# A change to a kernel

A Trainium2 kernel in raw Bass. Each change is traced through the code before it is run; then its result is given, and at the end why.

## The inputs

From the reference program:

~~~python
kernel_name = 'mk_adaln_d4_jaxref_r8_67c218'
~~~

The reference program's inputs, by name, type and shape:

~~~text
L0_attn_u: float32 [1, 2048, 128]
L0_attn_W_in: float32 [128, 2320]
L0_attn_conv_w: float32 [256, 4]
L0_attn_conv_b: float32 [256]
L0_attn_delta_param: float32 [16]
L0_attn_W_gate: float32 [128, 256]
L0_attn_norm_w: float32 [256]
L0_attn_W_out: float32 [256, 128]
L0_ffn_Wg: float32 [8, 128]
L0_ffn_W1: float32 [8, 512, 128]
L0_ffn_b1: float32 [8, 512]
L0_ffn_W2: float32 [8, 128, 512]
L0_ffn_b2: float32 [8, 128]
L0_c: float32 [1, 128]
L0_wmod: float32 [128, 768]
L1_attn_W_write: float32 [128, 128]
L1_attn_W_read: float32 [128, 128]
L1_attn_decay: float32 []
L1_attn_log_alpha: float32 []
L1_ffn_ln_g: float32 [128]
L1_ffn_ln_b: float32 [128]
L1_ffn_bn_g: float32 [128]
L1_ffn_bn_b: float32 [128]
L1_ffn_bn_mean: float32 [128]
L1_ffn_bn_var: float32 [128]
L1_ffn_Wr: float32 [128, 8]
L1_ffn_br: float32 [8]
L1_ffn_W_down: float32 [8, 128, 64]
L1_ffn_b_down: float32 [8, 64]
L1_ffn_W_up: float32 [8, 64, 128]
L1_ffn_b_up: float32 [8, 128]
L1_c: float32 [1, 128]
L1_wmod: float32 [128, 768]
L2_attn_Wq: float32 [8, 128, 128]
L2_attn_bq: float32 [8, 128]
L2_attn_Wk: float32 [8, 128, 128]
L2_attn_bk: float32 [8, 128]
L2_attn_Wv: float32 [8, 128, 128]
L2_attn_bv: float32 [8, 128]
L2_attn_Wo: float32 [8, 128, 128]
L2_attn_bo: float32 [8, 128]
L2_attn_ln1_s: float32 [8, 128]
L2_attn_ln1_b: float32 [8, 128]
L2_attn_Wf1: float32 [8, 128, 512]
L2_attn_bf1: float32 [8, 512]
L2_attn_Wf2: float32 [8, 512, 128]
L2_attn_bf2: float32 [8, 128]
L2_attn_ln2_s: float32 [8, 128]
L2_attn_ln2_b: float32 [8, 128]
L2_ffn_w_gate: float32 [352, 128]
L2_ffn_w_up: float32 [352, 128]
L2_ffn_w_down: float32 [128, 352]
L2_c: float32 [1, 128]
L2_wmod: float32 [128, 768]
L3_attn_W_in: float32 [128, 256]
L3_attn_W_xproj: float32 [128, 128]
L3_attn_W_dt: float32 [64, 128]
L3_attn_b_dt: float32 [128]
L3_attn_W_out: float32 [128, 128]
L3_attn_b_out: float32 [128]
L3_attn_W_res: float32 [128, 32]
L3_attn_A_log: float32 [16]
L3_ffn_gate_w: float32 [16, 128]
L3_ffn_gate_bias: float32 [16]
L3_ffn_Wg: float32 [16, 64, 128]
L3_ffn_Wu: float32 [16, 64, 128]
L3_ffn_Wd: float32 [16, 128, 64]
L3_ffn_Ws_g: float32 [128, 128]
L3_ffn_Ws_u: float32 [128, 128]
L3_ffn_Ws_d: float32 [128, 128]
L3_c: float32 [1, 128]
L3_wmod: float32 [128, 768]
~~~

## The kernel

This version passes the check below. Parts that the changes do not touch are left out, as marked.

~~~python
from contextlib import ExitStack
import numpy as np
import concourse.bass as bass
from concourse import mybir
P = 128
T = 2048
CH = 512
NCH = T // CH
NT = T // P
ALU = mybir.AluOpType
ACT = mybir.ActivationFunctionType
F32 = mybir.dt.float32
AX_X = mybir.AxisListType.X
AX_XY = mybir.AxisListType.XY
class Stage:
# ... lines 16 to 20 left out
    def __exit__(self, *exc):
        if exc[0] is None:
            self.zero_semaphores()
        return self.ctx.__exit__(*exc)
    def sb(self, name, *shape):
        return self.ctx.enter_context(self.nc.sbuf_tensor(f"{self.name}_{name}", list(shape), F32))
    def ps(self, name, *shape):
        return self.ctx.enter_context(self.nc.psum_tensor(f"{self.name}_{name}", list(shape), F32))
    def sem(self, name):
        s = self.ctx.enter_context(self.nc.semaphore(f"{self.name}_{name}"))
        self.sems.append(s)
        return s
    def zero_semaphores(self):
        for s in self.sems:
            self.nc.sync.sem_clear(s)
        self.nc.all_engine_barrier()
class Chain:
    def __init__(self, eng, sem):
        self.eng, self.sem, self.n = eng, sem, 0
    def link(self, ins):
        self.n += 1
        ins.then_inc(self.sem, 1)
        self.eng.wait_ge(self.sem, self.n)
def ch(j):
    return slice(j * CH, (j + 1) * CH)
def over(ap, n, axis=1):
    shape = list(ap.shape)
    return ap.unsqueeze(axis).broadcast_to(shape[:axis] + [n] + shape[axis:])
COLS = {"-1": -1.0, "1e-8": 1e-8, "1e-10": 1e-10, "ln_eps": 1e-5, "l2_eps": 1e-6, "rms_eps": 1.1920928955078125e-07,
        "one": 1.0}
def constant_parts():
    i = np.arange(P)
    row = lambda v: np.broadcast_to(np.asarray(v, np.float32), (P, len(v)))
# ... lines 54 to 61 left out
    lags = np.concatenate([np.maximum(i[None, :] - 1 - i[:, None], 0), np.broadcast_to(i, (P, P)),
                           (P - 1 - i)[:, None]], 1)
    return {
        "mean": np.full((P, P), 1.0 / P),
# ... lines 66 to 73 left out
        "eps32": row([1e-10] * 16 + [0.0] * 16),
        "h0": row(np.concatenate([0.01 * np.cos(phase), 0.01 * np.sin(phase)])),
        "cols": row(list(COLS.values())),
    }
class Constants:
    def __init__(self, tile):
        self.part, at = {}, 0
        for name, part in constant_parts().items():
            width = part.shape[1]
# ... lines 83 to 88 stand in the diff
    def col(self, name):
        k = list(COLS).index(name)
        return self.part["cols"][:, k:k + 1]
def load(nc, pairs, name):
    with Stage(nc, name) as st:
        loaded = st.sem("loaded")
        with nc.Block() as block:
            @block.sync
            def _(sp):
                for to, src in pairs[0::2]:
                    sp.dma_start(to, src).then_inc(loaded, 16)
                sp.wait_ge(loaded, 16 * len(pairs))
            @block.scalar
            def _(act):
                for to, src in pairs[1::2]:
                    act.dma_start(to, src).then_inc(loaded, 16)
def stage_modulation(nc, c, conds, wmods, mod):
    with Stage(nc, "mod") as st:
# ... lines 107 to 113 left out
        loaded, silu, done, step = st.sem("loaded"), st.sem("silu"), st.sem("done"), st.sem("step")
        with nc.Block() as block:
            @block.sync
            def _(sp):
                for layer in range(4):
                    sp.dma_start(cond[:, layer:layer + 1], conds[layer].rearrange("a d -> d a")).then_inc(loaded, 16)
                for layer in range(4):
                    sp.dma_start(w[:, layer], wmods[layer]).then_inc(loaded, 16)
            @block.scalar
            def _(act):
                act.wait_ge(loaded, 16 * 8)
                nc.scalar.activation(ex[:], cond[:], ACT.Exp, scale=-1.0).then_inc(silu, 1)
            @block.vector
            def _(dve):
# ... lines 128 to 130 left out
                chain.link(nc.vector.reciprocal(ex[:], ex[:]))
# ... lines 132 to 144 left out
            def _(pe):
                pe.wait_ge(silu, 2)
                for layer in range(4):
                    for k in range(6):
                        last = nc.tensor.matmul(ps[:, layer * 6 + k:layer * 6 + k + 1], w[:, layer, k * P:(k + 1) * P],
                                                act_c[:, layer:layer + 1], start=True, stop=True)
                last.then_inc(done, 1)
def stage_norm(nc, c, name, x, out, gain, shift, eps):
    with Stage(nc, name) as st:
        sq = st.sb("sq", P, T)
        var, root, r2, ve, rstd = [st.sb(n, P, NT) for n in "var root r2 ve rstd".split()]
        mean = [st.ps(f"mean{j}", P, CH) for j in range(NCH)]
        p_var = st.ps("p_var", P, NT)
        p_r = [st.ps(f"p_r{b}", P, CH) for b in range(3)]
        mean_done, centered, squared, var_done, var_read, log_done, root_done, step, rstd_done, spread, scaled = [
            st.sem(n) for n in ("mean_done centered squared var_done var_read log_done root_done step rstd_done "
                                "spread scaled").split()]
        with nc.Block() as block:
            @block.tensor
            def _(pe):
                for j in range(NCH):
                    nc.tensor.matmul(mean[j][:], c.mean, x[:, ch(j)], start=True, stop=True).then_inc(mean_done, 1)
                for t in range(NT):
                    if t % 4 == 0:
                        pe.wait_ge(squared, t // 4 + 1)
                    last = nc.tensor.matmul(p_var[:, t:t + 1], sq[:, t * P:(t + 1) * P], c.mean[:, 0:1], start=True, stop=True)
                last.then_inc(var_done, 1)
                pe.wait_ge(rstd_done, 1)
                for t in range(NT):
# ... lines 174 to 176 left out
                    last = nc.tensor.matmul(p_r[j % 3][:, (t % 4) * P:(t % 4 + 1) * P], rstd[:, t:t + 1].broadcast_to([P, P]),
# ... lines 178 to 181 left out
            def _(act):
                nc.scalar.preload_act_table_set("natural_log_exp_and_others")
                for j in range(NCH):
                    act.wait_ge(centered, j + 1)
                    nc.scalar.activation(sq[:, ch(j)], out[:, ch(j)], ACT.Square).then_inc(squared, 1)
                act.wait_ge(var_read, 1)
                nc.scalar.activation(root[:], var[:], ACT.Ln).then_inc(log_done, 1)
                act.wait_ge(log_done, 1)
                nc.scalar.activation(root[:], root[:], ACT.Exp, scale=-0.5).then_inc(root_done, 1)
            @block.vector
            def _(dve):
                chain = Chain(dve, step)
                for j in range(NCH):
                    dve.wait_ge(mean_done, j + 1)
                    nc.vector.tensor_tensor(out[:, ch(j)], x[:, ch(j)], mean[j][:], ALU.subtract).then_inc(centered, 1)
# ... lines 197 to 209 left out
DS = 64
DH = 16
def stage_conv(nc, c, h, w_x, conv_w, conv_b, xc):
    with Stage(nc, "conv") as st:
# ... lines 214 to 216 left out
        zeroed, projected, copied, step, summed = [st.sem(n) for n in "zeroed projected copied step summed".split()]
        with nc.Block() as block:
            @block.tensor
            def _(pe):
                for k in range(2):
                    for j in range(NCH):
                        nc.tensor.matmul(ps[k * NCH + j][:], w_x[:, k * P:(k + 1) * P], h[:, ch(j)],
                                         start=True, stop=True).then_inc(projected, 1)
# ... lines 225 to 255 left out
def stage_ssm(nc, c, x, h, xc, w_b, w_c, w_dt, w_gate, w_out, delta, gate):
    with Stage(nc, "ssm") as st:
# ... lines 258 to 278 left out
            def _(act):
                nc.scalar.preload_act_table_set("natural_log_exp_and_others")
            @block.vector
            def _(dve):
                nc.vector.memset(state[:], 0.0).then_inc(start, 1)
# ... lines 284 to 292 left out
        with nc.Fori(0, NT) as i:
# ... lines 294 to 359 left out
            with ExitStack() as banks, nc.Block() as block:
# ... lines 361 to 365 left out
                def _(pe):
# ... lines 367 to 374 left out
                    for q in range(4):
# ... lines 376 to 384 left out
                        for r in range(4):
                            hd = head_at(q, r)
                            rows = slice((hd % 2) * DS, (hd % 2 + 1) * DS)
# ... lines 388 to 485 left out
def layer0_mixer(nc, c, a, mod, x, h):
    m = mod[:, 0]
    stage_norm(nc, c, "n0a", x, h, m[:, 1:2], m[:, 0:1], 1e-5)
    with Stage(nc, "l0a") as st:
        w_in = st.sb("w_in", P, 2320)
# ... lines 491 to 504 left out
            def _(dve):
                for k in range(2):
                    nc.vector.tensor_scalar(w_out[:, k], w_out[:, k], norm_w[:, k:k + 1], None, ALU.mult)
# ... lines 508 to 525 left out
def flat(ap):
    return ap.rearrange("p a b -> p (a b)")
# ... lines 528 to 547 left out
            def _(act):
                act_program(act)
# ... lines 550 to 558 left out
def weights_top2(nc, st, c, logits, cw):
    code, hot1, hot2, left = [st.sb(k, P, NT, 8) for k in "code hot1 hot2 left".split()]
    m1, m2, place, e2, den = [st.sb(k, P, NT) for k in "m1 m2 place e2 den".split()]
# ... lines 562 to 579 left out
def stage_experts_gelu(nc, c, x, h, cwt, w1, b1, w2, b2, gate):
    E, K = 8, 4
    units = [(e, k) for e in range(E) for k in range(K)]
    with Stage(nc, "eg") as st:
# ... lines 584 to 589 left out
        with nc.Fori(0, NCH) as j:
            tok = bass.ds(j * CH, CH)
            with nc.Block() as block:
# ... lines 593 to 614 left out
                def _(act):
                    for u, (e, k) in enumerate(units):
                        act.wait_ge(hidden, u + 1)
                        if u >= 2:
                            act.wait_ge(scaled, u - 1)
                        nc.scalar.activation(act_out[u % 2][:], p_h[u % 3][:], ACT.Gelu,
                                             bias=b1[:, e, k:k + 1]).then_inc(activated, 1)
# ... lines 622 to 644 left out
    bias = st.bias
# ... lines 646 to 688 left out
        p_g, p_u = [[st.ps(f"p_{n}{b}", P, CH) for b in range(2)] for n in "gu"]
# ... lines 690 to 716 left out
                def _(act):
                    for u in range(U):
                        act.wait_ge(gates, u + 1)
                        if u >= 2:
                            act.wait_ge(gated, u - 1)
                        nc.scalar.activation(sg[u % 2][:], p_g[u % 2][:], ACT.Silu).then_inc(activated, 1)
# ... lines 723 to 757 left out
def layer3_experts(nc, c, a, mod, x, h):
    m = mod[:, 3]
    stage_norm(nc, c, "n3b", x, h, m[:, 4:5], m[:, 3:4], 1e-5)
    with Stage(nc, "l3f") as st:
# ... lines 762 to 764 left out
        bias = st.sb("bias", P, 16)
# ... lines 766 to 775 left out
def stage_memory(nc, c, x, hp, w_write, w_read, decay, log_alpha, gate):
    with Stage(nc, "mem") as st:
# ... lines 778 to 783 left out
        alpha, alpha_inv = st.sb("alpha", P, 1), st.sb("alpha_inv", P, 1)
        memory = st.sb("memory", P, P)
        rt, wt, wtok, v, vg, rg, sc, reads, tmp = [st.sb(n, P, P) for n in "rt wt wtok v vg rg sc reads tmp".split()]
# ... lines 787 to 790 left out
            def _(act):
                nc.scalar.activation(alpha[:], log_alpha, ACT.Sigmoid)
                nc.scalar.activation(alpha_inv[:], log_alpha, ACT.Sigmoid, scale=-1.0)
                nc.scalar.activation(powers[:, 0:1], decay, ACT.Sigmoid).then_inc(gamma_made, 1)
# ... lines 795 to 834 left out
                def _(act):
                    nc.scalar.activation(wt[:], hp[:, tok], ACT.Copy).then_inc(taken, 1)
                    act.wait_ge(projected, 2)
                    nc.scalar.activation(wtok[:], p_wt[:], ACT.Copy).then_inc(turned_read, 1)
                    act.wait_ge(read_done, 1)
                    nc.scalar.activation(reads[:], p_r[:], ACT.Copy).then_inc(reads_copied, 1)
# ... lines 841 to 952 left out
            def _(dve):
                nc.vector.memset(hp[:, 0:1], 0.0)
        stage_norm(nc, c, "n1a", x, hp[:, 1:T + 1], m[:, 1:2], m[:, 0:1], 1e-5)
        stage_memory(nc, c, x, hp, w_write[:], w_read[:], decay[:], log_alpha[:], m[:, 2:3])
def layer1_adapter(nc, c, a, mod, x, h):
    m = mod[:, 1]
    stage_norm(nc, c, "n1b", x, h, m[:, 4:5], m[:, 3:4], 1e-5)
    with Stage(nc, "l1f") as st:
# ... lines 961 to 964 left out
        pairs = [(tile[:], a[f"L1_ffn_{n}"].partition_broadcast(P) if n == "br" else a[f"L1_ffn_{n}"])
# ... lines 966 to 969 left out
FF = 4
BLOCK_COLS = {"Wq": 128, "Wk": 128, "Wv": 128, "Wo": 128, "Wf1": 512, "Wf2": 512, "bq": 1, "bk": 1, "bv": 1, "bo": 1,
              "ln1_s": 1, "ln1_b": 1, "bf1": 4, "bf2": 1, "ln2_s": 1, "ln2_b": 1}
def stage_linear_attention(nc, c, cur, w):
    with Stage(nc, "la") as st:
# ... lines 975 to 987 left out
        with nc.Block() as block:
            @block.tensor
            def _(pe):
                for j in range(NCH):
                    for n, (bank, name) in enumerate(((p_k, "Wk"), (p_q, "Wq"), (p_v, "Wv"))):
                        before, kind = divmod(3 * j + n - 8, 3)
# ... lines 994 to 1060 left out
def stage_feed_forward(nc, c, cur, w):
    units = [(j, k) for j in range(NCH) for k in range(FF)]
    with Stage(nc, "ff") as st:
# ... lines 1064 to 1068 left out
        with nc.Block() as block:
# ... lines 1070 to 1088 left out
            def _(act):
# ... lines 1090 to 1094 left out
                for u, (j, k) in enumerate(units):
# ... lines 1096 to 1098 left out
                    nc.scalar.activation(hid[u % 3][:], p_h[u % 3][:], ACT.Gelu_apprx_tanh,
                                         bias=w["bf1"][:, k:k + 1]).then_inc(activated, 1)
# ... lines 1101 to 1104 left out
            def _(dve):
                for j in range(NCH):
                    dve.wait_ge(out_done, j + 1)
                    dve.wait_ge(summed, FF * (j + 1))
                    nc.vector.tensor_tensor(cur[:, ch(j)], cur[:, ch(j)], out[j % 2][:], ALU.add).then_inc(added, 1)
# ... lines 1110 to 1112 left out
        def _(dve):
            for j in range(NCH):
                nc.vector.scalar_tensor_tensor(out=x[:, ch(j)], in0=y[:, ch(j)], scalar=gate, in1=x[:, ch(j)],
                                               op0=ALU.mult, op1=ALU.add)
# ... lines 1117 to 1153 left out
def stage_quantize_weights(nc, c, raw_gu, raw_d, wq_gu, wq_d):
    with Stage(nc, "qw") as st:
        N = 8 * P
        mag, q, pick, sign = [st.sb(n, P, N) for n in "mag q pick sign".split()]
        scale, inv = st.sb("scale", P, 64), st.sb("inv", P, 64)
# ... lines 1159 to 1162 left out
            def _(act):
                nc.scalar.activation(sign[0:IP, 0:N], raw_gu, ACT.Sign).then_inc(signed, 1)
                act.wait_ge(quantized, 1)
                nc.scalar.activation(sign[:, 0:INTER], raw_d, ACT.Sign).then_inc(signed, 1)
# ... lines 1167 to 1192 left out
def stage_fp4_mlp(nc, c, x, h, wq_gu, wq_d, gate):
    G = 4
    with Stage(nc, "fp4") as st:
        ht, mag, q, pick, sign = [st.sb(n, P, G * P) for n in "ht mag q pick sign".split()]
        scale, inv = st.sb("scale", P, 32), st.sb("inv", P, 32)
# ... lines 1198 to 1204 left out
        step, sliced, turned, copied, signed, quantized, q_turned, q_copied = [st.sem(n) for n in (
            "step sliced turned copied signed quantized q_turned q_copied").split()]
        proj_g, proj_u, silu_done, hid_made, hsigned, hquantized, h_turned, h_copied, out_done = [st.sem(n) for n in (
            "proj_g proj_u silu_done hid_made hsigned hquantized h_turned h_copied out_done").split()]
        with nc.Fori(0, NCH) as j:
            tok = bass.ds(j * CH, CH)
            with ExitStack() as banks, nc.Block() as block:
                p_t = banks.enter_context(nc.psum_tensor("fp4_p_t", [P, G, P], F32))
                p_q = banks.enter_context(nc.psum_tensor("fp4_p_q", [P, G, P], F32))
                p_g, p_u = [[banks.enter_context(nc.psum_tensor(f"fp4_p_{n}{b}", [P, CH], F32)) for b in range(2)]
                            for n in "gu"]
# ... lines 1216 to 1242 left out
                def _(dve):
# ... lines 1244 to 1249 left out
                    quantize(nc, chain, ht[:], mag[:], q[:], pick[:], scale[:], inv[:], sign[:], P, 32).then_inc(quantized, 1)
# ... lines 1251 to 1261 left out
            with ExitStack() as banks, nc.Block() as block:
# ... lines 1263 to 1284 left out
            st.zero_semaphores()
def layer2_fp4(nc, c, a, mod, x, h):
    m = mod[:, 2]
    stage_norm(nc, c, "n2b", x, h, m[:, 4:5], m[:, 3:4], 1e-5)
    with Stage(nc, "l2f") as st:
        raw_gu, raw_d = st.sb("raw_gu", IP, 8, P), st.sb("raw_d", P, INTER)
        wq_gu, wq_d = st.sb("wq_gu", P, 2 * INTER), st.sb("wq_d", IP, IK, P)
        load(nc, [(raw_gu[:, 0:4], a["L2_ffn_w_gate"].rearrange("(k p) n -> p k n", p=IP)),
                  (raw_gu[:, 4:8], a["L2_ffn_w_up"].rearrange("(k p) n -> p k n", p=IP)),
                  (raw_d[:], a["L2_ffn_w_down"])], "l2f_load")
        stage_quantize_weights(nc, c, raw_gu[:].rearrange("p k n -> p (k n)"), raw_d[:], wq_gu[:], wq_d[:])
# ... lines 1296 to 1325 stand in the diff
        rv, e2s = to_dve3[:, 0:SN], to_dve3[:, SN:2 * SN]
# ... lines 1327 to 1354 stand in the diff
        def times_c(b, k):
            return nc.vector.tensor_tensor(prod[:, quarter(k)], rows[b][:, quarter(k), 3, :],
# ... lines 1357 to 1363 stand in the diff
                load_rows(sp, 0, 0)
            @block.scalar
            def _(act):
                nc.scalar.preload_act_table_set("natural_log_exp_and_others")
                act.wait_ge(dt_a, 2)
                nc.scalar.activation(expo[:], expo[:], ACT.Exp).then_inc(alpha, 1)
                act.wait_ge(alpha, 1)
                for n in range(2):
                    for k in range(2):
                        make_am(0, n, k).then_inc(am_made, 1)
            @block.vector
            def _(dve):
                for k in range(2):
# ... lines 1377 to 1387 stand in the diff
                nc.vector.memset(rec[:], 1.01).then_inc(begun, 1)
# ... lines 1389 to 1560 stand in the diff
        low = [st.sb(f"low{b}", 64, CH) for b in range(2)]
        sp_in, sp_a = st.sb("sp_in", P, T), st.sb("sp_a", P, T)
        z, z2 = st.sb("z", P, T), st.sb("z2", P, T)
        rbc = st.sb("rbc", P, NT, 128)
        sq = st.sb("sq", P, NT, 32)
        n2 = st.sb("n2", P, NT, 16)
        zero = st.sb("zero", SC, 128)
        (projected, silu_done, low_done, low_copied, dt_done, in_ready, abs_ready, exp_done, rbc_done,
         rbc_read, step, n2_ready, ln_ready, rn_ready, zeroed, rows_ready, stored) = [st.sem(n) for n in (
             "projected silu_done low_done low_copied dt_done in_ready abs_ready exp_done rbc_done "
             "rbc_read step n2_ready ln_ready rn_ready zeroed rows_ready stored").split()]
        with ExitStack() as banks, nc.Block() as block:
            p_p = [banks.enter_context(nc.psum_tensor(f"ri_p{b}", [P, CH], F32)) for b in range(8)]
            @block.tensor
            def _(pe):
                for k in range(2):
                    for j in range(NCH):
                        nc.tensor.matmul(p_p[k * NCH + j][:], w_in[:, k * P:(k + 1) * P], h[:, ch(j)],
                                         start=True, stop=True).then_inc(projected, 1)
            @block.scalar
            def _(act):
                for k, to in enumerate((x_in, sz)):
                    for j in range(NCH):
                        act.wait_ge(projected, k * NCH + j + 1)
                        nc.scalar.activation(to[:, ch(j)], p_p[k * NCH + j][:], ACT.Silu)
        with ExitStack() as banks, nc.Block() as block:
# ... lines 1587 to 1607 left out
            def _(act):
# ... lines 1609 to 1614 left out
                for j in range(NCH):
                    act.wait_ge(abs_ready, j + 1)
                    nc.scalar.activation(sp_a[:, ch(j)], sp_a[:, ch(j)], ACT.Exp, scale=-1.0).then_inc(exp_done, 1)
                act.wait_ge(n2_ready, 1)
                nc.scalar.activation(n2[:], n2[:], ACT.Ln).then_inc(ln_ready, 1)
                act.wait_ge(ln_ready, 1)
                nc.scalar.activation(n2[:], n2[:], ACT.Exp, scale=-0.5).then_inc(rn_ready, 1)
            @block.vector
            def _(dve):
                chain = Chain(dve, step)
                nc.vector.memset(zero[:], 0.0).then_inc(zeroed, 1)
                nc.vector.memset(dt_sb[:, T:T + SC], 0.0)
                nc.vector.memset(dtx[:, T:T + SC], 0.0)
# ... lines 1628 to 1638 left out
                chain.link(nc.vector.tensor_tensor(res, res, over(c.eps32, NT), ALU.add))
# ... lines 1640 to 1644 left out
                chain.link(nc.vector.reciprocal(z[:], z[:]))
# ... lines 1646 to 1658 left out
                for k in range(2):
                    half = rbc[:, :, 16 * k:16 * k + 16]
# ... lines 1661 to 1663 left out
            def _(sp):
                rows = tab.rearrange("t k n -> t (k n)")
                sp.wait_ge(zeroed, 1)
                sp.dma_start(rows[T:T + SC, :], zero[:]).then_inc(stored, 16)
                sp.wait_ge(rows_ready, 2)
                sp.dma_start(rows[0:T, :].rearrange("(i p) n -> p i n", p=P), rbc[:]).then_inc(stored, 16)
                sp.wait_ge(stored, 32)
# ... lines 1671 to 1687 left out
            def _(pe):
                for j in range(NCH):
                    pe.wait_ge(gated, j + 1)
                    nc.tensor.matmul(p_o[j][:], w_out, yz[:, ch(j)], start=True, stop=True).then_inc(out_done, 1)
def layer3_resonance(nc, c, a, mod, x, h):
    m = mod[:, 3]
    stage_norm(nc, c, "n3a", x, h, m[:, 1:2], m[:, 0:1], 1e-5)
    with Stage(nc, "l3a") as st:
        w_in, w_rbc = st.sb("w_in", P, 2 * P), st.sb("w_rbc", P, 128)
# ... lines 1697 to 1702 left out
        dt_sb, dtx = st.sb("dt", P, T + SC), st.sb("dtx", P, T + SC)
        y = st.sb("y", P, SC + T)
        tab = nc.dram_tensor("recurrence_rows", [T + SC, 4, 32], F32, kind="Internal").ap()
# ... lines 1706 to 1711 left out
            def _(act):
                nc.scalar.activation(a_neg[:], a_neg[:], ACT.Exp).then_inc(a_exp, 1)
            @block.vector
            def _(dve):
                nc.vector.tensor_scalar(w_rbc[:, 64:80], w_rbc[:, 64:80], -1.0, None, ALU.mult)
                dve.wait_ge(a_exp, 1)
                nc.vector.tensor_scalar(a_neg[:], a_neg[:], -1.0, None, ALU.mult)
# ... lines 1719 to 1738 left out
            def _(sp):
                sp.dma_start(a["out"], x[:]).then_inc(stored, 16)
                sp.wait_ge(stored, 16)
# ... lines 1742 to 1798 left out
~~~

## The check

Each version is built for the chip and then run in the instruction-level simulator with its race detector on. The run must end, and the outputs must be finite and agree with the reference within bounds. A version can fail by a data race, a semaphore race, a deadlock, NaN or inf, wrong values, a read of memory that it has not written, or a refusal by the build. The simulator fills memory that was never written with NaN and refuses most reads of bytes that still belong to an earlier tile.

## Change 1, to the kernel above

~~~diff
--- before.py
+++ after.py
@@ -83,6 +83,7 @@
             self.part[name] = tile[:, at:at + width]
             at += width
         q = self.part
+        self.square = tile[:, 0:4 * P]
         self.mean, self.ident, self.upto, self.before, self.bits = (q[n] for n in "mean ident upto before bits".split())
         self.head, self.sel8 = q["head"], q["sel8"]
         self.sel_pair, self.rank, self.eps32, self.h0 = (q[n] for n in "sel_pair rank eps32 h0".split())
@@ -1296,30 +1297,29 @@
         stage_fp4_mlp(nc, c, x, h, wq_gu, wq_d, m[:, 5:6])
 SN = 16
 SC = 32
-NB = 8
+NCHUNK = T // SC
 AT_EXP = 13
-MADE_AHEAD = 8
+MADE_AHEAD = 10
+FILLERS = 3
 def stage_scan(nc, c, dt_sb, dtx, y_out, tab, a_neg):
     with Stage(nc, "scan") as st:
         rows = [st.sb(f"rows{b}", P, SC, 4, 32) for b in range(2)]
-        drive = [st.sb(f"drive{b}", P, SC, 2, 32, 2) for b in range(2)]
+        drive = [st.sb(f"drive{b}", P, SC, 2, 32) for b in range(2)]
         expo = st.sb("expo", P, SC, SN)
         am = [st.sb(f"am{b}", P, SC, 2, SN) for b in range(2)]
         hist = [st.sb(f"hist{b}", P, SC, 2, SN) for b in range(2)]
         prod = st.sb("prod", P, SC, 32)
         rec, t2, den = [st.sb(n, P, SN) for n in "rec t2 den".split()]
-        v, csq, xam, cdot, units, gsq, ug = [st.sb(n, P, 2, SN) for n in "v csq xam cdot units gsq ug".split()]
-        un, g = [st.sb(n, P, 2, SN, 2) for n in "un g".split()]
+        v, vsq, csq, xam, cdot, un, gu, g, ug = [st.sb(n, P, 2, SN) for n in "v vsq csq xam cdot un gu g ug".split()]
         eps64 = st.sb("eps64", P, 2, 32)
-        vm = st.sb("vm", P, 2, 2, SN)
-        dots = st.sb("dots", P, 2, 2, SN)
+        vm, dots, units = [st.sb(n, P, 2, 2, SN) for n in "vm dots units".split()]
         power = st.sb("power", P, 2, SN, 2)
-        pairs = st.sb("pairs", P, 64)
+        pairs = st.sb("pairs", P, 2, 64)
         carr = [st.ps(f"carr{b}", P, 512) for b in range(2)]
         to_act, to_act2, in_act, to_dve, to_dve2, to_dve3 = [
             st.ps(n, P, 512) for n in "to_act to_act2 in_act to_dve to_dve2 to_dve3".split()]
         c2, w, s_floor = to_act[:, 0:SN], to_act[:, 32:64], to_act[:, 64:96]
-        v2, g2 = to_act2[:, 0:SN], to_act2[:, SN:2 * SN]
+        v2, s_dir = to_act2[:, 0:SN], to_act2[:, 32:64]
         lm1, lm2, lv, lc, lg, lgd, smag = (in_act[:, k * SN:(k + 1) * SN] for k in range(7))
         zrc, mag = to_dve[:, 0:32], to_dve[:, 32:48]
         lmag, rg = to_dve2[:, 0:SN], to_dve2[:, SN:2 * SN]
@@ -1327,28 +1327,28 @@
         odd = lambda tile: tile.rearrange("p (n k) -> p n k", k=2)[:, :, 1]
         flat = lambda t: t[:].rearrange("p c n -> p (c n)")
         (rows_in, dt_a, alpha, am_made, drive_made, y_prod, y_sum, begun, h_ready, carrier, t2_ready, lm1_ready,
-         lv_ready, lm2_ready, rv_ready, lmag_ready, csq_ready, lc_ready, rc_ready, mag_ready, lg_ready, lgd_ready,
-         smag_ready, rg_ready, e2s_ready, v_ready, v2_ready, vm_ready, dots_ready, al_ready, xam_ready, c2_ready,
-         cdot_ready, units_ready, cross_ready, w_terms, w_ready, un_ready, p_ready, s_ready, g_ready, gsq_ready, g2_ready,
-         ug_ready, den_ready, rec_ready, mag_twice, zeroed) = [st.sem(n) for n in (
+         lm2_ready, lmag_ready, lv_ready, rv_ready, csq_ready, lc_ready, w_in, mag_ready, lg_ready, lgd_ready,
+         smag_ready, rg_ready, e2s_ready, v_ready, vsq_ready, v2_ready, vm_ready, dots_ready, al_ready, xam_ready,
+         c2_ready, cdot_ready, w_ready, units_ready, un_ready, cross_ready, p_ready, s_ready, gu_ready, g_ready,
+         ug_ready, den_ready, rec_ready, zeroed) = [st.sem(n) for n in (
              "rows_in dt_a alpha am_made drive_made y_prod y_sum begun h_ready carrier t2_ready lm1_ready "
-             "lv_ready lm2_ready rv_ready lmag_ready csq_ready lc_ready rc_ready mag_ready lg_ready lgd_ready "
-             "smag_ready rg_ready e2s_ready v_ready v2_ready vm_ready dots_ready al_ready xam_ready c2_ready "
-             "cdot_ready units_ready cross_ready w_terms w_ready un_ready p_ready s_ready g_ready gsq_ready g2_ready "
-             "ug_ready den_ready rec_ready mag_twice zeroed").split()]
+             "lm2_ready lmag_ready lv_ready rv_ready csq_ready lc_ready w_in mag_ready lg_ready lgd_ready "
+             "smag_ready rg_ready e2s_ready v_ready vsq_ready v2_ready vm_ready dots_ready al_ready xam_ready "
+             "c2_ready cdot_ready w_ready units_ready un_ready cross_ready p_ready s_ready gu_ready g_ready "
+             "ug_ready den_ready rec_ready zeroed").split()]
         def load_rows(sp, t0, b):
-            sp.dma_start(rows[b][:], tab[bass.ds(t0, SC), :, :].partition_broadcast(P)).then_inc(rows_in, 16)
+            sp.dma_start(rows[b][:], tab[t0:t0 + SC, :, :].partition_broadcast(P)).then_inc(rows_in, 16)
         quarter = lambda k: slice(k * (SC // 4), (k + 1) * (SC // 4))
         half = lambda k: slice(k * (SC // 2), (k + 1) * (SC // 2))
         def dt_times_a(t0, k):
             n = SC // 2
             return nc.vector.tensor_tensor(
-                expo[:, half(k)], dt_sb[:, bass.ds(t0 + k * n, n)].unsqueeze(2).broadcast_to([P, n, SN]),
+                expo[:, half(k)], dt_sb[:, t0 + k * n:t0 + (k + 1) * n].unsqueeze(2).broadcast_to([P, n, SN]),
                 over(a_neg[:], n), ALU.mult)
         def make_drive(t0, b, r):
             return nc.vector.scalar_tensor_tensor(
-                out=drive[b][:, r].rearrange("p k n j -> p (k n) j")[:, :, 1], in0=rows[b][:, r, 1:3].rearrange("p k n -> p (k n)"),
-                scalar=dtx[:, bass.ds(t0 + r, 1)], in1=eps64[:].rearrange("p k n -> p (k n)"), op0=ALU.mult, op1=ALU.add)
+                out=drive[b][:, r].rearrange("p k n -> p (k n)"), in0=rows[b][:, r, 1:3].rearrange("p k n -> p (k n)"),
+                scalar=dtx[:, t0 + r:t0 + r + 1], in1=eps64[:].rearrange("p k n -> p (k n)"), op0=ALU.mult, op1=ALU.add)
         def make_am(b, n, k):
             scale, bias = ((-0.25, 1.25), (-1.0, 1.0))[n]
             return nc.scalar.activation(am[b][:, half(k), n], expo[:, half(k)], ACT.Copy, scale=scale, bias=bias)
@@ -1357,7 +1357,7 @@
                                            hist[b][:, quarter(k)].rearrange("p t c n -> p t (c n)"), ALU.mult)
         def sum_y(t0, k):
             q = SC // 4
-            return nc.vector.tensor_reduce(y_out[:, bass.ds(t0 + k * q, q)], prod[:, quarter(k)], AX_X, ALU.add)
+            return nc.vector.tensor_reduce(y_out[:, t0 + k * q:t0 + (k + 1) * q], prod[:, quarter(k)], AX_X, ALU.add)
         with nc.Block() as block:
             @block.sync
             def _(sp):
@@ -1377,11 +1377,8 @@
                     dt_times_a(0, k).then_inc(dt_a, 1)
                 nc.vector.memset(zrc, 0.0).then_inc(begun, 1)
                 nc.vector.memset(pairs[:], 0.0).then_inc(begun, 1)
-                nc.vector.memset(un[:], 0.0).then_inc(begun, 1)
-                for b in range(2):
-                    nc.vector.memset(drive[b][:], 0.0).then_inc(begun, 1)
                 nc.vector.memset(eps64[:], 0.0).then_inc(begun, 1)
-                dve.wait_ge(begun, 6)
+                dve.wait_ge(begun, 3)
                 nc.vector.tensor_copy(eps64[:, 0], c.eps32).then_inc(begun, 1)
                 nc.vector.tensor_copy(eps64[:, 1, SN:2 * SN], c.eps32[:, 0:SN]).then_inc(begun, 1)
                 nc.vector.memset(rows[1][:], 0.0).then_inc(begun, 1)
@@ -1389,172 +1386,161 @@
                 nc.vector.memset(hist[1][:], 0.0).then_inc(zeroed, 1)
                 dve.wait_ge(zeroed, 1)
                 nc.vector.tensor_copy(hist[1][:, SC - 1].rearrange("p c n -> p (c n)"), c.h0).then_inc(begun, 1)
-                dve.wait_ge(begun, 11)
+                dve.wait_ge(begun, 8)
                 dve.wait_ge(rows_in, 16)
                 for r in range(SC):
                     make_drive(0, 0, r).then_inc(drive_made, 1)
         st.zero_semaphores()
-        with nc.Fori(0, T // (NB * SC)) as i:
-            t_base = i * (NB * SC)
-            with nc.Block() as block:
-                @block.sync
-                def _(sp):
-                    for m in range(NB):
-                        sp.wait_ge(y_prod, 4 * m + 4)
-                        load_rows(sp, t_base + (m + 1) * SC, (m + 1) % 2)
-                    sp.wait_ge(rows_in, 16 * NB)
-                @block.tensor
-                def _(pe):
-                    for s in range(NB * SC):
-                        b, r = (s - 1) // SC % 2, (s - 1) % SC
-                        nc.tensor.matmul(carr[s % 2][:, 0:32], c.mean, c.eps32, start=True, stop=False)
-                        if s:
-                            pe.wait_ge(h_ready, s)
-                        nc.tensor.matmul(carr[s % 2][:, 0:32], c.mean, hist[b][:, r].rearrange("p c n -> p (c n)"),
-                                         start=False, stop=True).then_inc(carrier, 1)
-                @block.scalar
-                def _(act):
-                    for s in range(NB * SC):
-                        m, r = divmod(s, SC)
-                        if s:
-                            act.wait_ge(rec_ready, s)
-                        nc.scalar.activation(t2[:], rec[:], ACT.Square, bias=-1.0).then_inc(t2_ready, 1)
-                        act.wait_ge(t2_ready, s + 1)
-                        nc.scalar.activation(lm1, t2[:], ACT.Ln, bias=1e-8).then_inc(lm1_ready, 1)
-                        act.wait_ge(lm1_ready, s + 1)
-                        nc.scalar.activation(lm2, lm1, ACT.Exp, scale=0.5).then_inc(lm2_ready, 1)
-                        act.wait_ge(v2_ready, s + 1)
-                        nc.scalar.activation(lv, v2, ACT.Ln).then_inc(lv_ready, 1)
-                        act.wait_ge(lm2_ready, s + 1)
-                        nc.scalar.activation(lmag, lm2, ACT.Ln, bias=1e-8).then_inc(lmag_ready, 1)
-                        act.wait_ge(lv_ready, s + 1)
-                        nc.scalar.activation(rv, lv, ACT.Exp, scale=-0.5).then_inc(rv_ready, 1)
-                        act.wait_ge(carrier, s + 1)
-                        nc.scalar.activation(flat(csq), carr[s % 2][:, 0:32], ACT.Square).then_inc(csq_ready, 1)
-                        act.wait_ge(c2_ready, s + 1)
-                        nc.scalar.activation(lc, c2, ACT.Ln).then_inc(lc_ready, 1)
-                        act.wait_ge(lc_ready, s + 1)
-                        nc.scalar.activation(odd(zrc), lc, ACT.Exp, scale=-0.5).then_inc(rc_ready, 1)
-                        act.wait_ge(w_ready, s + 1)
-                        nc.scalar.activation(mag, odd(w), ACT.Exp).then_inc(mag_ready, 1)
-                        nc.scalar.activation(drive[m % 2][:, r, 0, :, 0].rearrange("p (c n) -> p c n", c=2),
-                                             over(odd(w), 2), ACT.Exp).then_inc(mag_twice, 1)
-                        if r in (AT_EXP, AT_EXP + 1):
-                            k = r - AT_EXP
-                            act.wait_ge(dt_a, 2 * m + k + 1)
-                            nc.scalar.activation(expo[:, half(k)], expo[:, half(k)], ACT.Exp).then_inc(alpha, 1)
-                        if AT_EXP + 2 <= r < AT_EXP + 6:
-                            n, k = divmod(r - AT_EXP - 2, 2)
-                            act.wait_ge(alpha, 2 * m + k + 1)
-                            make_am((m + 1) % 2, n, k).then_inc(am_made, 1)
-                        act.wait_ge(s_ready, s + 1)
-                        nc.scalar.activation(lg, odd(s_floor), ACT.Ln, bias=1e-8).then_inc(lg_ready, 1)
-                        act.wait_ge(lg_ready, s + 1)
-                        nc.scalar.activation(smag, lg, ACT.Exp, scale=0.5).then_inc(smag_ready, 1)
-                        act.wait_ge(smag_ready, s + 1)
-                        nc.scalar.activation(e2s, smag, ACT.Exp, scale=-2.0).then_inc(e2s_ready, 1)
-                        act.wait_ge(g2_ready, s + 1)
-                        nc.scalar.activation(lgd, g2, ACT.Ln, bias=1e-36).then_inc(lgd_ready, 1)
-                        act.wait_ge(lgd_ready, s + 1)
-                        nc.scalar.activation(rg, lgd, ACT.Exp, scale=-0.5).then_inc(rg_ready, 1)
-                @block.vector
-                def _(dve):
-                    pl_aml = power[:].rearrange("p j n k -> p j (n k)")
-                    for s in range(NB * SC):
-                        m, r = divmod(s, SC)
-                        b = m % 2
-                        h_in = hist[(s - 1) // SC % 2][:, (s - 1) % SC]
-                        if s and r == 0:
-                            dve.wait_ge(drive_made, SC * m)
-                            dve.wait_ge(am_made, 4 * m)
-                        if s:
-                            dve.wait_ge(h_ready, s)
-                        nc.vector.tensor_tensor(flat(v), h_in.rearrange("p c n -> p (c n)"), c.eps32,
-                                                ALU.add).then_inc(v_ready, 1)
-                        dve.wait_ge(t2_ready, s + 1)
-                        nc.vector.scalar_tensor_tensor(out=v2, in0=h_in[:, 0], scalar=2e-10, in1=t2[:],
-                                                       op0=ALU.mult, op1=ALU.add).then_inc(v2_ready, 1)
-                        dve.wait_ge(v_ready, s + 1)
-                        nc.vector.tensor_tensor(vm[:].rearrange("p k c n -> p k (c n)"), over(flat(v), 2),
-                                                drive[b][:, r, :, :, 1], ALU.mult).then_inc(vm_ready, 1)
-                        dve.wait_ge(vm_ready, s + 1)
-                        nc.vector.tensor_tensor(dots[:, 0], vm[:, :, 0], vm[:, :, 1], ALU.add).then_inc(dots_ready, 1)
-                        dve.wait_ge(lmag_ready, s + 1)
-                        nc.vector.tensor_tensor(power[:, :, :, 1], am[b][:, r], over(lmag, 2),
-                                                ALU.mult).then_inc(al_ready, 1)
-                        dve.wait_ge(al_ready, s + 1)
-                        nc.vector.tensor_tensor(xam[:], rows[b][:, r, 0, :].rearrange("p (c n) -> p c n", c=2),
-                                                over(power[:, 1, :, 1], 2), ALU.mult).then_inc(xam_ready, 1)
-                        dve.wait_ge(csq_ready, s + 1)
-                        nc.vector.tensor_tensor(c2, csq[:, 0], csq[:, 1], ALU.add).then_inc(c2_ready, 1)
-                        dve.wait_ge(xam_ready, s + 1)
-                        nc.vector.tensor_tensor(flat(cdot), carr[s % 2][:, 0:32], flat(xam),
-                                                ALU.mult).then_inc(cdot_ready, 1)
-                        dve.wait_ge(dots_ready, 2 * s + 1)
-                        nc.vector.scalar_tensor_tensor(out=dots[:, 1], in0=v[:], scalar=-1e-10, in1=dots[:, 0],
-                                                       op0=ALU.mult, op1=ALU.add).then_inc(dots_ready, 1)
-                        dve.wait_ge(cdot_ready, s + 1)
-                        nc.vector.tensor_tensor(power[:, 0, :, 0], cdot[:, 0], cdot[:, 1],
-                                                ALU.add).then_inc(w_terms, 1)
-                        dve.wait_ge(rv_ready, s + 1)
-                        dve.wait_ge(dots_ready, 2 * s + 2)
-                        nc.vector.tensor_tensor(units[:], dots[:, 1], over(rv, 2), ALU.mult).then_inc(units_ready, 1)
-                        dve.wait_ge(w_terms, s + 1)
-                        dve.wait_ge(rc_ready, s + 1)
-                        nc.vector.tensor_tensor_scan(w, zrc, pl_aml[:, 0], 0.0, ALU.mult, ALU.add).then_inc(w_ready, 1)
-                        nc.vector.tensor_tensor(un[:, :, :, 1], v[:], over(rv, 2), ALU.mult).then_inc(un_ready, 1)
-                        dve.wait_ge(units_ready, s + 1)
-                        nc.vector.tensor_tensor(odd(pairs[:, 32:64]), units[:, 1], units[:, 1],
-                                                ALU.mult).then_inc(cross_ready, 1)
-                        if MADE_AHEAD <= r:
-                            if r == MADE_AHEAD:
-                                dve.wait_ge(rows_in, 16 * m + 16)
-                            for q in range((r - MADE_AHEAD) * SC // (SC - MADE_AHEAD), (r + 1 - MADE_AHEAD) * SC // (SC - MADE_AHEAD)):
-                                make_drive(t_base + (m + 1) * SC, 1 - b, q).then_inc(drive_made, 1)
-                        dve.wait_ge(mag_ready, s + 1)
-                        twice = pairs[:, 1:63].rearrange("p (j r) -> p j r", j=2)[:, :, 0:31:2]
-                        nc.vector.tensor_tensor(twice, over(mag, 2), over(units[:, 0], 2), ALU.add).then_inc(p_ready, 1)
-                        dve.wait_ge(mag_twice, s + 1)
-                        dve.wait_ge(un_ready, s + 1)
-                        nc.vector.tensor_tensor_scan(g[:].rearrange("p c n j -> p (c n j)"), un[:].rearrange("p c n j -> p (c n j)"),
-                                                     drive[b][:, r, 0].rearrange("p n j -> p (n j)"), 0.0, ALU.mult,
-                                                     ALU.add).then_inc(g_ready, 1)
-                        dve.wait_ge(p_ready, s + 1)
-                        dve.wait_ge(cross_ready, s + 1)
-                        nc.vector.tensor_tensor_scan(s_floor, pairs[:, 0:32], pairs[:, 32:64], 0.0, ALU.mult,
-                                                     ALU.add).then_inc(s_ready, 1)
-                        dve.wait_ge(g_ready, s + 1)
-                        nc.vector.tensor_tensor(gsq[:], g[:, :, :, 1], g[:, :, :, 1], ALU.mult).then_inc(gsq_ready, 1)
-                        dve.wait_ge(gsq_ready, s + 1)
-                        nc.vector.tensor_tensor(g2, gsq[:, 0], gsq[:, 1], ALU.add).then_inc(g2_ready, 1)
-                        kind, k = divmod(r, 4)
-                        if kind == 0:
-                            times_c(1 - b, k).then_inc(y_prod, 1)
-                        if kind == 1:
-                            dve.wait_ge(y_prod, 4 * m + k + 1)
-                            sum_y(t_base + m * SC, k).then_inc(y_sum, 1)
+        with nc.Block() as block:
+            @block.sync
+            def _(sp):
+                for m in range(NCHUNK - 1):
+                    sp.wait_ge(y_prod, 4 * m + 4)
+                    load_rows(sp, (m + 1) * SC, (m + 1) % 2)
+                sp.wait_ge(rows_in, 16 * (NCHUNK - 1))
+            @block.tensor
+            def _(pe):
+                for s in range(T):
+                    b, r = (s - 1) // SC % 2, (s - 1) % SC
+                    nc.tensor.matmul(carr[s % 2][:, 0:32], c.mean, c.eps32, start=True, stop=False)
+                    if s:
+                        pe.wait_ge(h_ready, s)
+                    nc.tensor.matmul(carr[s % 2][:, 0:32], c.mean, hist[b][:, r].rearrange("p c n -> p (c n)"),
+                                     start=False, stop=True).then_inc(carrier, 1)
+            @block.scalar
+            def _(act):
+                for s in range(T):
+                    m, r = divmod(s, SC)
+                    if s:
+                        act.wait_ge(rec_ready, s)
+                    nc.scalar.activation(t2[:], rec[:], ACT.Square, bias=-1.0).then_inc(t2_ready, 1)
+                    act.wait_ge(t2_ready, s + 1)
+                    nc.scalar.activation(lm1, t2[:], ACT.Ln, bias=1e-8).then_inc(lm1_ready, 1)
+                    act.wait_ge(lm1_ready, s + 1)
+                    nc.scalar.activation(lm2, lm1, ACT.Exp, scale=0.5).then_inc(lm2_ready, 1)
+                    act.wait_ge(lm2_ready, s + 1)
+                    nc.scalar.activation(lmag, lm2, ACT.Ln, bias=1e-8).then_inc(lmag_ready, 1)
+                    act.wait_ge(carrier, s + 1)
+                    nc.scalar.activation(flat(csq), carr[s % 2][:, 0:32], ACT.Square).then_inc(csq_ready, 1)
+                    act.wait_ge(v2_ready, s + 1)
+                    nc.scalar.activation(lv, v2, ACT.Ln).then_inc(lv_ready, 1)
+                    act.wait_ge(c2_ready, s + 1)
+                    nc.scalar.activation(lc, c2, ACT.Ln).then_inc(lc_ready, 1)
+                    act.wait_ge(lv_ready, s + 1)
+                    nc.scalar.activation(rv, lv, ACT.Exp, scale=-0.5).then_inc(rv_ready, 1)
+                    act.wait_ge(lc_ready, s + 1)
+                    nc.scalar.activation(odd(zrc), lc, ACT.Exp, scale=-0.5).then_inc(w_in, 1)
+                    act.wait_ge(w_ready, s + 1)
+                    nc.scalar.activation(mag, odd(w), ACT.Exp).then_inc(mag_ready, 1)
+                    if r in (AT_EXP, AT_EXP + 1) and m + 1 < NCHUNK:
+                        k = r - AT_EXP
+                        act.wait_ge(dt_a, 2 * m + k + 1)
+                        nc.scalar.activation(expo[:, half(k)], expo[:, half(k)], ACT.Exp).then_inc(alpha, 1)
+                    if AT_EXP + 2 <= r < AT_EXP + 6 and m + 1 < NCHUNK:
+                        n, k = divmod(r - AT_EXP - 2, 2)
+                        act.wait_ge(alpha, 2 * m + k + 1)
+                        make_am((m + 1) % 2, n, k).then_inc(am_made, 1)
+                    act.wait_ge(s_ready, 2 * s + 1)
+                    nc.scalar.activation(lg, odd(s_floor), ACT.Ln, bias=1e-8).then_inc(lg_ready, 1)
+                    act.wait_ge(s_ready, 2 * s + 2)
+                    nc.scalar.activation(lgd, odd(s_dir), ACT.Ln, bias=1e-36).then_inc(lgd_ready, 1)
+                    act.wait_ge(lg_ready, s + 1)
+                    nc.scalar.activation(smag, lg, ACT.Exp, scale=0.5).then_inc(smag_ready, 1)
+                    act.wait_ge(lgd_ready, s + 1)
+                    nc.scalar.activation(rg, lgd, ACT.Exp, scale=-0.5).then_inc(rg_ready, 1)
+                    act.wait_ge(smag_ready, s + 1)
+                    nc.scalar.activation(e2s, smag, ACT.Exp, scale=-2.0).then_inc(e2s_ready, 1)
+            @block.vector
+            def _(dve):
+                pl_aml = power[:].rearrange("p j n k -> p j (n k)")
+                flat4 = lambda t: t[:].rearrange("p k c n -> p (k c) n")
+                for s in range(T):
+                    m, r = divmod(s, SC)
+                    b = m % 2
+                    h_in = hist[(s - 1) // SC % 2][:, (s - 1) % SC]
+                    if s and r == 0:
+                        dve.wait_ge(drive_made, SC * m)
+                        dve.wait_ge(am_made, 4 * m)
+                    if s:
+                        dve.wait_ge(h_ready, s)
+                    nc.vector.tensor_tensor(flat(v), h_in.rearrange("p c n -> p (c n)"), c.eps32,
+                                            ALU.add).then_inc(v_ready, 1)
+                    dve.wait_ge(v_ready, s + 1)
+                    nc.vector.tensor_tensor(vsq[:], v[:], v[:], ALU.mult).then_inc(vsq_ready, 1)
+                    nc.vector.tensor_tensor(vm[:].rearrange("p k c n -> p k (c n)"), over(flat(v), 2),
+                                            drive[b][:, r], ALU.mult).then_inc(vm_ready, 1)
+                    dve.wait_ge(vsq_ready, s + 1)
+                    nc.vector.tensor_tensor(v2, vsq[:, 0], vsq[:, 1], ALU.add).then_inc(v2_ready, 1)
+                    dve.wait_ge(vm_ready, s + 1)
+                    nc.vector.tensor_tensor(dots[:, 1], vm[:, :, 0], vm[:, :, 1], ALU.add).then_inc(dots_ready, 1)
+                    dve.wait_ge(lmag_ready, s + 1)
+                    nc.vector.tensor_tensor(power[:, :, :, 1], am[b][:, r], over(lmag, 2),
+                                            ALU.mult).then_inc(al_ready, 1)
+                    dve.wait_ge(al_ready, s + 1)
+                    nc.vector.tensor_tensor(xam[:], rows[b][:, r, 0, :].rearrange("p (c n) -> p c n", c=2),
+                                            over(power[:, 1, :, 1], 2), ALU.mult).then_inc(xam_ready, 1)
+                    dve.wait_ge(csq_ready, s + 1)
+                    nc.vector.tensor_tensor(c2, csq[:, 0], csq[:, 1], ALU.add).then_inc(c2_ready, 1)
+                    dve.wait_ge(xam_ready, s + 1)
+                    nc.vector.tensor_tensor(flat(cdot), carr[s % 2][:, 0:32], flat(xam), ALU.mult).then_inc(cdot_ready, 1)
+                    dve.wait_ge(dots_ready, 2 * s + 1)
+                    nc.vector.scalar_tensor_tensor(out=dots[:, 0], in0=v[:], scalar=-1e-10, in1=dots[:, 1],
+                                                   op0=ALU.mult, op1=ALU.add).then_inc(dots_ready, 1)
+                    dve.wait_ge(cdot_ready, s + 1)
+                    nc.vector.tensor_tensor(power[:, 0, :, 0], cdot[:, 0], cdot[:, 1], ALU.add).then_inc(w_in, 1)
+                    dve.wait_ge(w_in, 2 * s + 2)
+                    nc.vector.tensor_tensor_scan(w, zrc, pl_aml[:, 0], 0.0, ALU.mult, ALU.add).then_inc(w_ready, 1)
+                    dve.wait_ge(rv_ready, s + 1)
+                    nc.vector.tensor_tensor(flat4(units), flat4(dots), over(rv, 4), ALU.mult).then_inc(units_ready, 1)
+                    nc.vector.tensor_tensor(un[:], v[:], over(rv, 2), ALU.mult).then_inc(un_ready, 1)
+                    dve.wait_ge(units_ready, s + 1)
+                    nc.vector.tensor_tensor(pairs[:, :, 33:64:2], units[:, :, 1], units[:, :, 1],
+                                            ALU.mult).then_inc(cross_ready, 1)
+                    dve.wait_ge(mag_ready, s + 1)
+                    for k in range(2):
+                        twice = pairs[:, k, 1:63].rearrange("p (j r) -> p j r", j=2)[:, :, 0:31:2]
+                        nc.vector.tensor_tensor(twice, over(mag, 2), over(units[:, k, 0], 2), ALU.add).then_inc(p_ready, 1)
+                    dve.wait_ge(p_ready, 2 * s + 1)
+                    nc.vector.tensor_tensor_scan(s_floor, pairs[:, 0, 0:32], pairs[:, 0, 32:64], 0.0, ALU.mult,
+                                                 ALU.add).then_inc(s_ready, 1)
+                    dve.wait_ge(p_ready, 2 * s + 2)
+                    nc.vector.tensor_tensor_scan(s_dir, pairs[:, 1, 0:32], pairs[:, 1, 32:64], 0.0, ALU.mult,
+                                                 ALU.add).then_inc(s_ready, 1)
+                    nc.vector.tensor_tensor(gu[:], un[:], over(mag, 2), ALU.mult).then_inc(gu_ready, 1)
+                    dve.wait_ge(gu_ready, s + 1)
+                    nc.vector.tensor_tensor(flat(g), flat(gu), drive[b][:, r, 0], ALU.add).then_inc(g_ready, 1)
+                    kind, k = divmod(r, 4)
+                    if kind == 0:
+                        times_c(1 - b, k).then_inc(y_prod, 1)
+                    if kind == 1:
+                        dve.wait_ge(y_prod, 4 * m + k + 1)
+                        sum_y(m * SC, k).then_inc(y_sum, 1)
+                    if m + 1 < NCHUNK:
                         if r in (8, 9):
                             if m:
                                 dve.wait_ge(am_made, 4 * m)
-                            dt_times_a(t_base + (m + 1) * SC, r - 8).then_inc(dt_a, 1)
-                        dve.wait_ge(e2s_ready, s + 1)
-                        nc.vector.tensor_scalar(den[:], e2s, 0.5, 0.5, ALU.mult, ALU.add).then_inc(den_ready, 1)
-                        dve.wait_ge(den_ready, s + 1)
-                        nc.vector.reciprocal(rec[:], den[:]).then_inc(rec_ready, 1)
-                        dve.wait_ge(rg_ready, s + 1)
-                        nc.vector.tensor_tensor(ug[:], g[:, :, :, 1], over(rg, 2), ALU.mult).then_inc(ug_ready, 1)
-                        dve.wait_ge(rec_ready, s + 1)
-                        dve.wait_ge(ug_ready, s + 1)
-                        nc.vector.scalar_tensor_tensor(out=hist[b][:, r], in0=over(rec[:], 2), scalar=-1.0, in1=ug[:],
-                                                       op0=ALU.add, op1=ALU.mult).then_inc(h_ready, 1)
-            st.zero_semaphores()
-        with nc.Block() as block:
-            @block.vector
-            def _(dve):
+                            dt_times_a((m + 1) * SC, r - 8).then_inc(dt_a, 1)
+                        if r >= MADE_AHEAD:
+                            if r == MADE_AHEAD:
+                                dve.wait_ge(rows_in, 16 * m + 16)
+                            first, last = ((q - MADE_AHEAD) * SC // (SC - MADE_AHEAD) for q in (r, r + 1))
+                            for q in range(first, last):
+                                make_drive((m + 1) * SC, 1 - b, q).then_inc(drive_made, 1)
+                    dve.wait_ge(e2s_ready, s + 1)
+                    nc.vector.tensor_scalar(den[:], e2s, 0.5, 0.5, ALU.mult, ALU.add).then_inc(den_ready, 1)
+                    dve.wait_ge(rg_ready, s + 1)
+                    nc.vector.tensor_tensor(ug[:], g[:], over(rg, 2), ALU.mult).then_inc(ug_ready, 1)
+                    dve.wait_ge(den_ready, s + 1)
+                    nc.vector.reciprocal(rec[:], den[:]).then_inc(rec_ready, 1)
+                    dve.wait_ge(rec_ready, s + 1)
+                    nc.vector.scalar_tensor_tensor(out=hist[b][:, r], in0=over(rec[:], 2), scalar=-1.0, in1=ug[:],
+                                                   op0=ALU.add, op1=ALU.mult).then_inc(h_ready, 1)
                 for k in range(4):
+                    if k == 0:
+                        dve.wait_ge(h_ready, T)
                     times_c(1, k).then_inc(y_prod, 1)
                 for k in range(4):
-                    dve.wait_ge(y_prod, k + 1)
+                    dve.wait_ge(y_prod, 4 * NCHUNK + k + 1)
                     sum_y(T, k).then_inc(y_sum, 1)
 def stage_resonant_inputs(nc, c, h, w_in, w_rbc, w_lr, w_dt, b_dt, x_in, sz, dt_sb, dtx, tab):
     with Stage(nc, "ri") as st:
~~~

### Trace

1. The hunks in order.
 - `Constants` gains `self.square`, a view of `tile`. No bytes are added.
 - Constants: `NB` is removed, and `NCHUNK = 64`, `MADE_AHEAD = 10` and `FILLERS = 3` come in.
 - SBUF: `drive` loses its last axis, and `vsq`, `gu` and an unpaired `g` and `un` come in. `gsq` goes. `units` and `pairs` double.
 - PSUM: `g2` gives way to `s_dir = to_act2[:, 32:64]`.
 - Semaphores: `w_in`, `vsq_ready` and `gu_ready` come in; `rc_ready`, `w_terms`, `mag_twice`, `gsq_ready` and `g2_ready` go.
 - Helpers take static slices. The setup block drops three memsets, so its `begun` waits become 3 and 8.
 - The `Fori` becomes one block of 2048 Python-unrolled steps. ScalarE and VectorE work is reordered, and the tail joins the vector program.

2. Names and setup. The unpack list and the string both hold 46 names in one order. `begun`: `zrc`, `pairs` and `eps64` make 3; two eps copies, `rows[1]`, `rec` and the `h0` copy make 8. Both waits agree. Every `drive` element is written by `make_drive`, which covers 64 outputs per row, so the dropped memsets are not needed. `un` is now written whole. `drive` shrinks from 32 KiB to 16 KiB over both buffers, more than the small tensors add, so space closes.

3. Chunk protocol. m=0: `times_c` at r=0..3 takes `y_prod` to 4, SP loads chunk 1 into `rows[1]`, and r=10 waits `rows_in` 16. m=31: SP waits 128, and VectorE waits `rows_in` 512. m=62 is the last load: 63 loads give 1008, which equals `16 * (NCHUNK - 1)`. At m=63 the guards on both engines skip the making of `dt_a`, `alpha`, `am` and `drive`. On entry to chunk m, `drive_made` is 32m: r=10..31 makes rows floor(0) through floor(22*32/22)=32. `am_made` is 4m. The tail waits `y_prod` 256+k+1 after 4 in each of 64 chunks, and reads `rows[1]` and `hist[1]`, the buffers of chunk 63. These counts close.

4. Can `w_in` be met by the wrong increments? ScalarE adds one with `odd(zrc)`, then stops at `act.wait_ge(w_ready, s + 1)`. VectorE adds one before `dve.wait_ge(w_in, 2 * s + 2)`. Neither can reach its next increment before the scan, so 2s+2 means both halves of step s. At s=0 the value is 2; at s=2047 it is 4096. The Trainium skill does not give a semaphore ceiling.

5. Bank conflicts.
 - `to_act2`: ScalarE reads `v2` before `mag`, and `s_dir` is written after `mag_ready`. The next `v2` follows `rg_ready`, which follows the `lgd` read.
 - `to_act`: `w` follows `lc` through `w_in`; `s_floor` follows the `mag` read; `lg` reads while `s_dir` is written in another bank.
 - `to_dve`: `zrc` of step s+1 follows `c2_ready`, issued after `gu` of step s has been waited for.
 - `to_dve3`: `e2s` follows `s_ready`, after both `rv` readers.
 - `carr`: `cdot` follows `csq_ready`; PE reuses a bank only after `h_ready` of two steps back.
 - `to_dve2`: `lmag` of step s+1 follows `rec_ready`, incremented by an instruction behind `ug` on the strict FIFO of VectorE.

 No pair is left open if a later completion covers an earlier instruction.

6. Arithmetic of `s_dir`. `pairs[:, k, 1:63]` hits 1,3..31 and 32,34..62, and the cross terms hit 33,35..63. The scan gives a at even places, then a*a + cross squared at odd ones. Index 0 of `dots` holds the floor form and index 1 the plain form, matching `s_floor` and `s_dir`. That is the squared length of `un*mag + drive0` when `un` has unit length. `v2` is now the exact square of `v`. Each VectorE instruction has at most one PSUM tensor input (`rv`, `mag` or `zrc`). The values close.

7. VectorE read-after-write with the explicit waits gone. The Trainium skill (VectorE: DVE Perf Modes) says that its DRAIN does not make a same-engine read-after-write safe, and that a semaphore or one intervening op removes the stale read it measured. Each dropped wait is taken in turn.
 - `dots[:, 0]` to `units`: the later `power[:, 0, :, 0]` increments `w_in`, and 2s+2 is waited for. Covered.
 - cross terms to `s_floor`: the later `twice` increments `p_ready`, waited at 2s+1. Covered.
 - `un` to `gu`: `p_ready` at 2s+2 is behind `un`. Covered.
 - `ug` to `hist`: `rec_ready` is behind `ug`. Covered.

8. The last such pair is `g` to `ug`. The writer is `nc.vector.tensor_tensor(flat(g), flat(gu), drive[b][:, r, 0], ALU.add).then_inc(g_ready, 1)`. The reader is `nc.vector.tensor_tensor(ug[:], g[:], over(rg, 2), ALU.mult)`. Is there a wait between them that needs `g` or anything behind it?
 At s=0 the stream after `g` is: `times_c(1, 0)` with its increment, `wait_ge(e2s_ready, 1)`, `den`, `wait_ge(rg_ready, 1)`, `ug`. `e2s` rests on `smag`, `lg` and `s_ready` 1. `rg` rests on `lgd` and `s_ready` 2. Both scans stand before `gu`, so neither wait implies that `g` has completed. `den_ready` is behind `g`, but its wait stands after `ug`.
 At s=4, `sum_y` waits `y_prod` 1, met at s=0. At s=1000 (m=31, r=8) the `dt_times_a` wait is `am_made` 124, met in chunk 30. At s=2047 nothing stands between but `den`. No line waits on `g_ready` at all; the removed code had `dve.wait_ge(g_ready, s + 1)` before `gsq`.

9. Could the intervening `den` settle it? On silicon the measured stale read goes away with one intervening op. The check works by ordering, however. This code itself waits with an op between in other pairs: `vm_ready` with `v2` between, `cdot_ready` with `dots[:, 0]` between, `den_ready` with `ug` between. The `g` bytes are the one read left with no semaphore path, at every step from s=0. Whether the detector accepts FIFO order plus `den` alone is not shown by any printed line.

10. Remaining places. Write-after-read on `g`, `ug`, `prod` and `un` is covered by the `h_ready` wait of the next step. `hist[1]` in the tail is covered by `dve.wait_ge(h_ready, T)`. No cycle appears: ScalarE at step s needs only VectorE results issued before VectorE waits for it. `lv` comes after `csq`, and `csq` needs only PE's `carrier`.

11. Weighing. Counts, banks, shapes and arithmetic close. The missing order from the `g` write to the `ug` read is present on every step and is met first at s=0. The forecast is a data race report on `g`. The main doubt is whether in-order VectorE execution with an op in between satisfies the detector, in which case the version would pass.

Verdict before the run: it fails with a data race (chance of passing: 40 in 100).

### Result

The version failed with a data race.

~~~text
RaceCondition: Single-core race (core 0)
READ(scan_g) without proper synchronization with prior op WRITE(scan_g) which is DVE instruction #2459, but this READ is only synchronized with DVE instructions through #2458.
Prior Instruction I-73037 : DVE TensorTensor wait:S[scan_gu_ready]>=1 out=[dt.float32@scan_g_set:[[32, 128], [1, 32]]] in=[dt.float32@scan_gu_set:[[32, 128], [1, 32]], dt.float32@scan_drive0_set:[[2048, 128], [1, 32]]] op=AluOpType.add  update:S[scan_g_ready]++1
Current Instruction I-73042 : DVE TensorTensor wait:S[scan_rg_ready]>=1 out=[dt.float32@scan_ug_set:[[32, 128], [1, 32]]] in=[dt.float32@scan_g_set:[[32, 128], [1, 32]], dt.float32@scan_to_dve2_set+16:[[512, 128], [0, 2], [1, 16]]] op=AluOpType.mult  update:S[scan_ug_ready]++1
~~~

## Trying a fix

Step 8 found this pair: instruction I-73037, DVE #2459, writes `scan_g`. I-73042, the `ug` product, waits only for `scan_rg_ready` 1, so its order reaches #2458, which is `gu`. The repair must make `ug` wait for `g_ready`.

~~~diff
--- before.py
+++ after.py
@@ -1530,4 +1530,5 @@
                     nc.vector.tensor_scalar(den[:], e2s, 0.5, 0.5, ALU.mult, ALU.add).then_inc(den_ready, 1)
                     dve.wait_ge(rg_ready, s + 1)
+                    dve.wait_ge(g_ready, s + 1)
                     nc.vector.tensor_tensor(ug[:], g[:], over(rg, 2), ALU.mult).then_inc(ug_ready, 1)
                     dve.wait_ge(den_ready, s + 1)
~~~

`g_ready` gets one increment per step, so `s + 1` means that the `g` of step s has completed, and its producer stands earlier on VectorE, so no cycle arises. The other same-engine reads in the loop have a wait on their producer or on a later VectorE instruction. The remaining risk is a fault that stopping at step 0 hid, such as a chunk handover or the accuracy of the new `s_dir` form; both counted out in the trace. Chance of passing: 86 in 100.

The patched version passed the check.

The run confirms that one wait on `g_ready` closes the race and that no hidden fault stood behind it in the check; the patched version was not run on a chip. The patch cures, and adds no order beyond the `g` read. Moving `dve.wait_ge(den_ready, s + 1)` ahead of `ug` should also serve, since `den` stands behind `g`; that form was not run. So "The repair must make `ug` wait for `g_ready`" is too strong. In "so its order reaches #2458" the reach is right and the reason is wrong: the `rg_ready` path reaches only the `s_dir` scan; the `gu_ready` wait before `g` covers `gu`.

## Why change 1 failed

The deciding rule comes from the message: with no drain between, a VectorE read needs semaphore order after the VectorE write of the same bytes, and queue order with an op between is not enough. Before the change, `dve.wait_ge(g_ready, s + 1)` ahead of `gsq` gave that order.

On a chip harm is unlikely. The Trainium skill's VectorE page reports that one intervening DVE op removed the stale reads it measured, and `den` always stands between. It also reports that AWS's compiler wants a semaphore here. This pair on hardware: not run.

The trace in hindsight. The forecast was right, and step 8 decided it. Its list of waits leaves out the `rows_in` wait at r=10, which does not need `g` either. Step 6 is false where it limits the PSUM inputs: "(`rv`, `mag` or `zrc`)". VectorE also reads `carr` in `cdot`, `lmag` in `power`, `e2s` in `den` and `rg` in `ug`; each instruction still has only one PSUM tensor input. The result settles the doubt of step 9: FIFO order with an op between does not satisfy the detector. The patched version leaves the covered pairs of step 7 and the shared `w_in` of step 4 as they were and passes, which supports both.

To carry over. When a change drops intermediate ops and their waits on VectorE, check for each remaining same-engine read that some wait before it needs the writer, or a later VectorE instruction, to have completed; a semaphore that is incremented but never waited on is the first place to look.
